# A change to a kernel

A Trainium2 kernel in raw Bass. Each change is traced through the code before it is run; then its result is given, and at the end why.

## The inputs

From the reference program:

~~~python
kernel_name = 'mk_macaron_d1_jaxref_r8_854fd5'
~~~

The reference program's inputs, by name, type and shape:

~~~text
L0_attn_x: float32 [8, 512, 128]
L0_attn_w_qkv: float32 [128, 192]
L0_attn_w_o: float32 [128, 128]
L0_ffn_w_gate: float32 [352, 128]
L0_ffn_w_up: float32 [352, 128]
L0_ffn_w_down: float32 [128, 352]
~~~

## The kernel

This version passes the check below. Parts that the changes do not touch are left out, as marked.

~~~python
import concourse.bass as bass
from concourse import mybir
from contextlib import ExitStack
def macaron_block(nc, x_in, w_qkv, w_o, w_gate, w_up, w_down, rope, out):
    F32, F32R, U32, I32 = mybir.dt.float32, mybir.dt.float32r, mybir.dt.uint32, mybir.dt.int32
    ALU = mybir.AluOpType
    ACT = mybir.ActivationFunctionType
    AX = mybir.AxisListType.X
    P = 128
    NB, T, D = x_in.shape
    NT = T // P
    FF = w_gate.shape[0]
    HD, G = 8, 4
    H = w_o.shape[0] // HD
    J = H // G
    HK = H + G
    QKV = w_qkv.shape[1]
    FC = -(-FF // P)
    FP = FC * P
    LAST = FF - (FC - 1) * P
    BLK = 16
    XB, HB = T // BLK * D // P, FF // BLK
    ROWS = 4 * HD
    ATT_SCALE = float(HD) ** -0.5
    UP = 2.0 ** 22
    FLOOR = 1.5 * UP
    MAGIC = 1597463007.0
    FIRST, END = -2, NB + 1
    LOOP = (2, NB - 2)
    def has(it):
        inner = not isinstance(it, int)
        return {
            "p1": inner or it <= NB - 3, "q": inner or -1 <= it <= NB - 2, "a": inner or 0 <= it < NB,
            "o": inner or 1 <= it <= NB, "f2": inner or it >= 2,
        }
    def linear(it, at):
        if isinstance(it, int):
            return at(it)
        step = at(LOOP[0] + 1) - at(LOOP[0])
        assert all(at(n + 1) - at(n) == step for n in range(LOOP[0], LOOP[1]))
        return it * step + (at(LOOP[0]) - LOOP[0] * step)
    def unit_slots(it):
        s, slots = has(it), {}
        if s["f2"]:
            slots |= {t: (2, it - 2, t) for t in range(NT)}
        if s["p1"]:
            slots |= {NT + t: (1, it + 2, t) for t in range(NT)}
        return slots
    def units(it):
        first = linear(it, lambda n: sum(len(unit_slots(m)) for m in range(FIRST, n)))
        found = {k: (first + n, *u) for n, (k, u) in enumerate(sorted(unit_slots(it).items()))}
        if isinstance(it, int) and it < LOOP[0]:
            return found, None
        if isinstance(it, int) and it > NB - 2:
            return found, (first - 1, 2, it - 3, NT - 1)
        return found, (first - 1, 1, it + 1, NT - 1)
    def ends_units(it):
        return isinstance(it, int) and (it < 1 or it == END)
    def misc_order(it):
        s = has(it)
        a, o, q, p = s["a"], s["o"], s["q"], s["p1"]
        return [name for there, name in (
            (a, "QT3"), (o, "PVT2"), (o, "PVT3"), (o, "OT"), (q, "XQT"), (o, "O"), (q, "QKV0"), (q, "QKV1"),
            (p, "X1T"), (a, "PVT0"), (a, "PVT1"), (o, "X2T"), (q, "KT"), (q, "QT0"), (q, "QT1"), (q, "QT2")) if there]
    def misc(it, name):
        base = linear(it, lambda n: sum(len(misc_order(m)) for m in range(FIRST, n)))
        return base + misc_order(it).index(name) + 1
    def misc_before(it, name):
        return misc(it - 1, name) if isinstance(it, int) else misc(it, name) - len(misc_order(it))
    def wait(eng, sem, value):
        if not isinstance(value, int) or value > 0:
            eng.wait_ge(sem, value)
    def wait_apart(eng, sem, value, passed):
        eng.wait_ge(sem, value)
        if not isinstance(value, int):
            eng.sem_inc(passed, 1)
    CHUNKS = [(0, 0, 2, 512), (0, 2, 2, 512), (1, 0, 2, 512), (1, 2, 2, 512), (2, 0, 4, 256), (3, 0, 4, 128)]
    NC = len(CHUNKS)
    READY = [2, 4, 5, 6]
    width = [T - P * kt for kt in range(NT)]
    poff = [J * sum(width[:kt]) for kt in range(NT)]
    PCOLS = J * sum(width)
    with ExitStack() as ctx:
        def sb(name, cols, dt=F32):
            return ctx.enter_context(nc.sbuf_tensor(name, [P, cols], dt))
        def sem(name):
            return ctx.enter_context(nc.semaphore(name))
        def sems(text):
            return [sem(name) for name in text.split()]
# ... lines 90 to 95 left out
        W = 3 * FP
# ... lines 97 to 102 left out
            def __init__(self, s, quantised=True):
                self.stats, self.mv = sb(s + "stats", NT * 6), sb(s + "mv", NT * 2)
                self.ve, self.rstd = sb(s + "ve", NT), sb(s + "rstd", NT)
                self.xn, self.xT = sb(s + "xn", T), sb(s + "xT", T)
                self.s_stats, self.s_mv, self.s_ve, self.s_rstd, self.s_xn = (
                    sem(s + n) for n in ("_stats", "_meanvar", "_vareps", "_rstd", "_normed"))
                if quantised:
                    self.max, self.scale, self.inv = sb(s + "max", XB), sb(s + "scale", XB), sb(s + "inv", XB)
                    self.a, self.abs, self.t, self.q, self.xq = (sb(s + n, T) for n in ("a", "abs", "t", "q", "xq"))
                    (self.s_max, self.s_scale, self.s_inv, self.s_a, self.s_abs, self.s_t, self.s_q, self.s_xq) = (
                        sem(s + n) for n in ("_max", "_scale", "_inv", "_scaled", "_abs", "_sum", "_code", "_quantised"))
        p1, p2, pq = Prep("p1"), Prep("p2"), Prep("pq", quantised=False)
# ... lines 115 to 118 left out
        R = HK * NT
        qk, sq, rc, rs, rot = (sb(n, R * HD) for n in ("qk", "sq", "rc", "rs", "rot"))
        qn, kn = sb("qn", NT * H * HD), sb("kn", NT * G * HD)
        ss, sv, y, yy, nrm, rinv = (sb(n, R) for n in ("ss", "sv", "y", "yy", "nrm", "rinv"))
        v_next = sb("v_next", NT * G * HD)
# ... lines 124 to 128 left out
        v_sb = sb("v_sb", NT * G * 32)
# ... lines 130 to 133 left out
        scores = ctx.enter_context(nc.psum_tensor("scores", [P, 2048], F32))
        pv_bank = ctx.enter_context(nc.psum_tensor("pv_bank", [P, 512], F32))
        bank_a = ctx.enter_context(nc.psum_tensor("bank_a", [P, 512], F32))
        bank_b = ctx.enter_context(nc.psum_tensor("bank_b", [P, 512], F32))
        misc_bank = ctx.enter_context(nc.psum_tensor("misc_bank", [P, 512], F32))
# ... lines 139 to 143 left out
        s_filled, s_evac = sems("misc_filled misc_evacuated")
        s_pool_passed, s_dve_passed = sems("pool_passed dve_passed")
# ... lines 146 to 149 left out
        s_ss, s_sq, s_nrm, s_rinv, s_rc, s_rs, s_rot, s_rn, s_hi, s_lo = sems(
            "qk_sumsq qk_squared newton qk_inv rope_cos rope_sin rotated qk_normed parts_high parts_low")
        s_k = [sem(f"kz_loaded{g}") for g in range(G)]
        s_v, s_score, s_exp, s_mask, s_pv, s_pve, s_rden, s_ox = sems(
            "v_ready scores_ready exp_ready probs_masked pv_done pv_evacuated rden_ready attention_added")
        NEWTON = 14
# ... lines 156 to 159 left out
        def run(eng, body):
            for it in range(FIRST, LOOP[0]):
                body(it)
            with eng.Fori(LOOP[0], LOOP[1]) as it:
                body(it)
            for it in range(LOOP[1], END + 1):
                body(it)
        @block.sync
        def _(sp):
# ... lines 169 to 183 left out
            def body(it):
                s, (mine, _) = has(it), units(it)
                if s["q"]:
                    sp.wait_ge(s_evac, misc(it, "KT"))
                    for g in range(G):
                        if s["a"]:
                            sp.wait_ge(s_score, it * (G * NC) + (g + 1) * NC)
                        for j in range(J):
                            sp.dma_start(kz[ROWS * j:ROWS * (j + 1), (J * g + j) * T:(J * g + j + 1) * T].bitcast(F32),
                                         kT[ROWS * g:ROWS * (g + 1), :].bitcast(F32)).then_inc(s_k[g], 16)
                if s["f2"]:
                    sp.wait_ge(s_x, mine[NT - 1][0] + 1)
                    sp.dma_start(out[bass.ds(it - 2, 1), :, :].rearrange("b (t p) d -> p (b t) d", p=P),
                                 xs(it - 2, 0, NT).rearrange("p (t d) -> p t d", d=D)).then_inc(s_stored, 16)
# ... lines 198 to 200 left out
        def _(pool):
# ... lines 202 to 206 left out
            pool.memset(half[:, :], -0.5).then_inc(s_const, 1)
            pool.memset(v_sb[:, :], 1.0).then_inc(s_const, 1)
            pool.memset(kz[:, :].bitcast(F32), 0.0).then_inc(s_const, 1)
            for n in range(2):
                pool.memset(hquant[n][:, FF:FP], 0.0).then_inc(s_const, 1)
            pool.wait_ge(s_const, 5)
            def rstd(p, b):
                pool.wait_ge(p.s_ve, b + 1)
                pool.tensor_tensor(p.rstd[:, :], p.ve[:, :], half[:, :], ALU.pow).then_inc(p.s_rstd, 1)
            def scale_x(p, b):
                pool.wait_ge(p.s_inv, b + 1)
                pool.tensor_tensor(blocks(p.a[:, :]), blocks(p.xn[:, :]), spread(p.inv[:, :], BLK),
                                   ALU.mult).then_inc(p.s_a, 1)
            def quantise_x(p, b):
                pool.wait_ge(p.s_q, b + 1)
                pool.tensor_tensor(blocks(p.xq[:, :]), blocks(p.q[:, :]), spread(p.scale[:, :], BLK),
                                   ALU.mult).then_inc(p.s_xq, 1)
            def scale_h(u):
                n, i = u[0], u[3] % 2
                pool.wait_ge(s_hinv, n + 1)
                pool.tensor_tensor(blocks(ha[i][:, :]), blocks(h[i][:, :]), spread(hinv[i][:, :], BLK),
                                   ALU.mult).then_inc(s_ha, 1)
            def quantise_h(u):
                n, i = u[0], u[3] % 2
                pool.wait_ge(s_hcode, n + 1)
                pool.tensor_tensor(blocks(hquant[i][:, 0:FF]), blocks(hq[i][:, :]), spread(hscale[i][:, :], BLK),
                                   ALU.mult).then_inc(s_hq, 1)
            def mask(it, g, kt):
                wait_apart(pool, s_exp, it * (G * NC) + g * NC + READY[kt], s_pool_passed)
                pr = probs[g % 2][:, poff[kt]:poff[kt] + J * width[kt]].rearrange("p (j n) -> p j n", j=J)[:, :, 0:P]
                pool.affine_select(out=pr, in_=pr, compare_op=ALU.is_ge, fill=0.0, base=0,
                                   pattern=[[0, J], [1, P]], channel_multiplier=-1).then_inc(s_mask, 1)
            def body(it):
                s, (mine, prev) = has(it), units(it)
                for k in range(8):
                    u = mine.get(k)
                    if u and prev:
                        quantise_h(prev)
                    if s["a"] and k == 1:
                        wait_apart(pool, s_evac, misc_before(it, "QKV1"), s_pool_passed)
                        if s["o"]:
                            wait_apart(pool, s_pv, it * (G * NT), s_pool_passed)
                        pool.tensor_copy(v_sb[:, :].rearrange("p (n r) -> p n r", r=32)[:, :, 0:HD],
                                         v_next[:, :].rearrange("p (n c) -> p n c", c=HD)).then_inc(s_v, 1)
                    if s["a"] and k % 2:
                        mask(it, k // 2, 1)
                    if k == 1 and s["p1"]:
                        scale_x(p1, it + 2)
                    if k == 2 and s["p1"]:
                        quantise_x(p1, it + 2)
                    if k == 4 and s["o"]:
                        scale_x(p2, it - 1)
                    if k == 5 and s["o"]:
                        quantise_x(p2, it - 1)
                    if k == 0 and s["p1"]:
                        rstd(p1, it + 2)
                    if k == 1 and s["q"]:
                        rstd(pq, it + 1)
                    if k == 3 and s["o"]:
                        rstd(p2, it - 1)
                    if u:
                        scale_h(u)
                        prev = u
                    if s["a"]:
                        for kt in ((2, 3) if k % 2 else (0,)):
                            mask(it, k // 2, kt)
                    if k == 4 and s["q"]:
                        rope_cosines(it)
                    if k == 5 and s["q"]:
                        rope_sines(it)
                if ends_units(it):
                    quantise_h(prev)
            four = lambda ap: ap.rearrange("p (t h c) -> p t h c", t=NT, c=HD)
            def table(n, lo, w):
                t = rope_sb[:, n * NT * HD:(n + 1) * NT * HD].rearrange("p (t c) -> p t c", c=HD)[:, :, lo:lo + w]
                return t.unsqueeze(2).to_broadcast([P, NT, HK, w])
            def rope_cosines(it):
                pool.wait_ge(s_rope, 16)
                pool.wait_ge(s_evac, misc(it, "QKV1"))
                pool.tensor_tensor(four(rc[:, :]), four(qk[:, :]), table(0, 0, HD), ALU.mult).then_inc(s_rc, 1)
            def rope_sines(it):
                b = it + 1
                for lo in (0, HD // 2):
                    hi = HD // 2 - lo
                    pool.tensor_tensor(four(rs[:, :])[:, :, :, lo:lo + HD // 2], four(qk[:, :])[:, :, :, hi:hi + HD // 2],
                                       table(1, lo, HD // 2), ALU.mult).then_inc(s_rs, 1)
                pool.wait_ge(s_rs, 2 * b + 2)
                pool.tensor_tensor(rot[:, :], rc[:, :], rs[:, :], ALU.add).then_inc(s_rot, 1)
            run(pool, body)
        @block.scalar
        def _(act):
            act.wait_ge(s_wa, 1)
            act.activation(wabs[:, :], wa[:, :], ACT.Abs, scale=UP).then_inc(s_wabs, 1)
            for n, (bank, dst) in enumerate(((bank_a, wgT), (bank_b, wuT), (misc_bank, wdT))):
                act.wait_ge(s_wT, n + 1)
                act.activation(dst[:, :], bank[:, 0:FP], ACT.Copy).then_inc(s_wevac, 1)
            def abs_h(u):
                n, i = u[0], u[3] % 2
                act.wait_ge(s_ha, n + 1)
                act.activation(habs[i][:, :], ha[i][:, :], ACT.Abs, scale=UP).then_inc(s_habs, 1)
            def tanh(u):
                n, i = u[0], u[3] % 2
                act.wait_ge(s_gate, n + 1)
                act.activation(th[i][:, :], bank_a[:, 0:FF], ACT.Tanh, scale=0.5).then_inc(s_th, 1)
            def evac_hT(u):
                n, i = u[0], u[3] % 2
                act.wait_ge(s_hT, n + 1)
                act.activation(hT[i][:, :], bank_a[:, 0:FP], ACT.Copy).then_inc(s_hTe, 1)
            def abs_x(p, b):
                act.wait_ge(p.s_a, b + 1)
                act.activation(p.abs[:, :], p.a[:, :], ACT.Abs, scale=UP).then_inc(p.s_abs, 1)
            def evac(it, name, dst):
                act.wait_ge(s_filled, misc(it, name))
                act.activation(dst, misc_bank[:, :], ACT.Copy).then_inc(s_evac, 1)
            def exps(it, n):
                g, (kt, j0, nj, step) = n // NC, CHUNKS[n % NC]
                act.wait_ge(s_score, it * (G * NC) + n + 1)
                wait(act, s_pv, it * (G * NT) + (g - 2) * NT + kt + 1)
                src = scores[:, (n % 2) * 1024:(n % 2) * 1024 + nj * step].rearrange("p (j n) -> p j n", j=nj)[:, :, 0:width[kt]]
                at = poff[kt] + j0 * width[kt]
                dst = probs[g % 2][:, at:at + nj * width[kt]].rearrange("p (j n) -> p j n", j=nj)
                act.activation(dst, src, ACT.Exp, scale=ATT_SCALE).then_inc(s_exp, 1)
            def evac_pv(it, g):
                act.wait_ge(s_pv, it * (G * NT) + (g + 1) * NT)
                act.activation(pv_sb[g % 2][:, :], pv_bank[:, :], ACT.Copy).then_inc(s_pve, 1)
            def evac_qkv(it, half_):
                act.wait_ge(s_filled, misc(it, f"QKV{half_}"))
                wait(act, s_v, it + 1)
                n = NT // 2
                src = misc_bank[:, 0:n * QKV].rearrange("p (t c) -> p t c", t=n)
                act.activation(qk[:, :].rearrange("p (t c) -> p t c", t=NT)[:, n * half_:n * half_ + n, :],
                               src[:, :, 0:HK * HD], ACT.Copy)
                act.activation(v_next[:, :].rearrange("p (t c) -> p t c", t=NT)[:, n * half_:n * half_ + n, :],
                               src[:, :, HK * HD:QKV], ACT.Copy).then_inc(s_evac, 1)
            def square_qk(it):
                act.wait_ge(s_evac, misc(it, "QKV1"))
                act.activation(sq[:, :], qk[:, :], ACT.Square).then_inc(s_sq, 1)
            def evac_kT(it):
                for g in range(G):
                    wait(act, s_k[g], (it + 1) * (16 * J))
                evac(it, "KT", kT[:, :])
            def evac_qT(it, g):
                evac(it, f"QT{g}", qT[:, g * T:(g + 1) * T])
            def body(it):
                s, (mine, prev) = has(it), units(it)
                for k in range(8):
                    u = mine.get(k)
                    if u and prev:
                        abs_h(prev)
                    if u:
                        tanh(u)
                    if k == 2 and s["o"]:
                        evac(it, "OT", oT[:, :])
                    if k == 3 and s["q"]:
                        evac_qkv(it, 0)
                    if k == 7 and s["q"]:
                        evac_kT(it)
                    if s["a"]:
                        exps(it, 3 * k)
                    if k == 2 and s["q"]:
                        evac(it, "XQT", pq.xT[:, :])
                    if k == 3 and s["q"]:
                        evac_qkv(it, 1)
                        square_qk(it)
                    if k == 6 and s["o"]:
                        evac(it, "X2T", p2.xT[:, :])
                    if k == 7 and s["q"]:
                        evac_qT(it, 0)
                    if u and prev:
                        evac_hT(prev)
                    if s["a"]:
                        exps(it, 3 * k + 1)
                    if k == 0 and s["a"]:
                        evac_qT(it, 3)
                    if k == 1 and s["p1"]:
                        abs_x(p1, it + 2)
                    if k == 3 and s["p1"]:
                        evac(it, "X1T", p1.xT[:, :])
                    if k == 4 and s["o"]:
                        abs_x(p2, it - 1)
                    if k == 7 and s["q"]:
                        evac_qT(it, 1)
                    if s["a"]:
                        exps(it, 3 * k + 2)
                    if k == 0 and s["o"]:
                        evac_pv(it - 1, G - 1)
                    if k in (2, 4, 6) and s["a"]:
                        evac_pv(it, k // 2 - 1)
                    if u:
                        prev = u
                if s["q"]:
                    evac_qT(it, 2)
                if ends_units(it):
                    abs_h(prev)
                    evac_hT(prev)
            run(act, body)
        @block.vector
        def _(dve):
            def stats(p, b):
                for t in range(NT):
                    dve.bn_stats(p.stats[:, 6 * t:6 * t + 6], xs(b, t)).then_inc(p.s_stats, 1)
                    yield
                wait_apart(dve, p.s_stats, b * NT + NT, s_dve_passed)
                for t in range(NT):
                    dve.bn_aggr(p.mv[:, 2 * t:2 * t + 2], p.stats[:, 6 * t:6 * t + 6]).then_inc(p.s_mv, 1)
                yield
                dve.wait_ge(p.s_mv, b * NT + NT)
                dve.tensor_scalar(p.ve[:, :].unsqueeze(2), p.mv[:, :].rearrange("p (t c) -> p t c", c=2)[:, :, 1:2],
                                  1e-5, None, ALU.add).then_inc(p.s_ve, 1)
                yield
            def normalise(p, b):
                dve.wait_ge(p.s_rstd, b + 1)
                for t in range(NT):
                    dve.tensor_scalar(p.xn[:, t * D:t * D + D], xs(b, t), p.mv[:, 2 * t:2 * t + 1], p.rstd[:, t:t + 1],
                                      ALU.subtract, ALU.mult).then_inc(p.s_xn, 1)
            def block_scales(src, mx, scale, inv, s_max, s_scale, s_inv, n, floor):
                dve.tensor_reduce(mx, blocks(src), axis=AX, op=ALU.max, apply_absolute_value=True).then_inc(s_max, 1)
                yield
                dve.wait_ge(s_max, n)
                dve.tensor_scalar(scale, mx, 1.0 / 6.0, floor, ALU.mult, ALU.max).then_inc(s_scale, 1)
                yield
                dve.wait_ge(s_scale, n)
                dve.reciprocal(inv, scale).then_inc(s_inv, 1)
                yield
            def codes(a, ab, t, q, s_abs, s_t, s_q, n):
                dve.wait_ge(s_abs, n)
                dve.scalar_tensor_tensor(out=t, in0=ab, scalar=FLOOR, in1=a, op0=ALU.max, op1=ALU.add).then_inc(s_t, 1)
                yield
                dve.wait_ge(s_t, n)
                dve.scalar_tensor_tensor(out=q, in0=ab, scalar=FLOOR, in1=t, op0=ALU.max, op1=ALU.subtract,
                                         reverse1=True).then_inc(s_q, 1)
                yield
            def alone(steps):
                for _ in steps:
                    pass
            def together(steps, fill):
                for _ in steps:
                    next(fill, None)
            dve.wait_ge(s_wload, 16 * 5)
            alone(block_scales(wraw[:, :], wmax[:, :], wscale[:, :], winv[:, :], s_wmax, s_wscale, s_winv, 1, 1e-12))
            dve.wait_ge(s_winv, 1)
            dve.tensor_tensor(blocks(wa[:, :]), blocks(wraw[:, :]), spread(winv[:, :], BLK), ALU.mult).then_inc(s_wa, 1)
            alone(codes(wa[:, :], wabs[:, :], wt[:, :], wraw[:, :], s_wabs, s_wt, s_wcode, 1))
            dve.wait_ge(s_wcode, 1)
            dve.tensor_tensor(blocks(wq[:, :]), blocks(wraw[:, :]), spread(wscale[:, :], BLK), ALU.mult).then_inc(s_wq, 1)
            def scales(p, b):
                dve.wait_ge(p.s_xn, b * NT + NT)
                yield from block_scales(p.xn[:, :], p.max[:, :], p.scale[:, :], p.inv[:, :], p.s_max, p.s_scale, p.s_inv,
                                        b + 1, 1e-12)
            def x_codes(p, b):
                yield from codes(p.a[:, :], p.abs[:, :], p.t[:, :], p.q[:, :], p.s_abs, p.s_t, p.s_q, b + 1)
            def hidden(u):
                n, i = u[0], u[3] % 2
                dve.wait_ge(s_th, n + 1)
                dve.scalar_tensor_tensor(out=h1[:, :], in0=th[i][:, :], scalar=1.0, in1=bank_a[:, 0:FF], op0=ALU.add,
                                         op1=ALU.mult).then_inc(s_gread, 1)
                yield
                dve.wait_ge(s_up, n + 1)
                dve.wait_ge(s_gread, n + 1)
                dve.tensor_tensor(h[i][:, :], h1[:, :], bank_b[:, 0:FF], ALU.mult).then_inc(s_uread, 1)
                yield
                dve.wait_ge(s_uread, n + 1)
                yield from block_scales(h[i][:, :], hmax[i][:, :], hscale[i][:, :], hinv[i][:, :], s_hmax, s_hscale, s_hinv, n + 1, 2e-12)
            def hidden_codes(u):
                n, i = u[0], u[3] % 2
                yield from codes(ha[i][:, :], habs[i][:, :], hsum[:, :], hq[i][:, :], s_habs, s_hsum, s_hcode, n + 1)
            def add_ffn(u):
                n, _, b, t = u
                dve.wait_ge(s_down, n + 1)
                dve.scalar_tensor_tensor(out=xs(b, t), in0=bank_b[:, 0:D], scalar=0.25, in1=xs(b, t), op0=ALU.mult,
                                         op1=ALU.add).then_inc(s_x, 1)
            def norm_pv(it, b, g):
                dve.wait_ge(s_filled, misc(it, f"PVT{g}"))
                src = misc_bank[:, :].rearrange("p (n c) -> p n c", c=32)
                dve.reciprocal(rden[:, :].unsqueeze(2), src[:, :, HD:HD + 1]).then_inc(s_rden, 1)
                dve.wait_ge(s_rden, b * G + g + 1)
                dst = o_tok[:, :].rearrange("p (t c) -> p t c", t=NT)[:, :, g * J * HD:(g + 1) * J * HD]
                dve.tensor_tensor(dst.rearrange("p t (j c) -> p t j c", c=HD),
                                  src.rearrange("p (t j) c -> p t j c", j=J)[:, :, :, 0:HD],
                                  rden[:, :].rearrange("p (t j) -> p t j", j=J).unsqueeze(3).to_broadcast([P, NT, J, HD]),
                                  ALU.mult).then_inc(s_evac, 1)
            def l2_norms(b):
                base = b * NEWTON
# ... lines 490 to 501 left out
                dve.tensor_scalar(y[:, :].bitcast(I32), y[:, :].bitcast(I32), -1.0, MAGIC, ALU.mult,
                                  ALU.add).then_inc(s_nrm, 1)
                yield
                for n in range(3):
                    dve.wait_ge(s_nrm, base + 3 * n + 3)
                    dve.tensor_tensor(yy[:, :], y[:, :], y[:, :], ALU.mult).then_inc(s_nrm, 1)
                    yield
                    dve.wait_ge(s_nrm, base + 3 * n + 4)
                    dve.scalar_tensor_tensor(out=yy[:, :], in0=yy[:, :], scalar=-0.5, in1=sv[:, :], op0=ALU.mult,
                                             op1=ALU.mult).then_inc(s_nrm, 1)
                    yield
                    dve.wait_ge(s_nrm, base + 3 * n + 5)
                    dve.scalar_tensor_tensor(out=y[:, :], in0=yy[:, :], scalar=1.5, in1=y[:, :], op0=ALU.add,
                                             op1=ALU.mult).then_inc(s_nrm, 1)
                    yield
                yield
                dve.wait_ge(s_nrm, base + 12)
                dve.tensor_tensor(nrm[:, :], ss[:, :], y[:, :], ALU.mult).then_inc(s_nrm, 1)
                yield
                dve.wait_ge(s_nrm, base + 13)
                dve.tensor_scalar(nrm[:, :], nrm[:, :], 1e-10, None, ALU.add).then_inc(s_nrm, 1)
                yield
                dve.wait_ge(s_nrm, base + NEWTON)
                dve.reciprocal(rinv[:, :], nrm[:, :]).then_inc(s_rinv, 1)
                yield
            def qk_parts(it):
                b = it + 1
                dve.wait_ge(s_rot, b + 1)
                dve.wait_ge(s_rinv, b + 1)
                heads = rot[:, :].rearrange("p (t h c) -> p t h c", t=NT, c=HD)
                inv = rinv[:, :].rearrange("p (t h) -> p t h", t=NT)
                for dst, lo, n in ((qn, 0, H), (kn, H, G)):
                    dve.tensor_tensor(dst[:, :].rearrange("p (t h c) -> p t h c", t=NT, c=HD), heads[:, :, lo:lo + n, :],
                                      inv[:, :, lo:lo + n].unsqueeze(3).to_broadcast([P, NT, n, HD]),
                                      ALU.mult).then_inc(s_rn, 1)
                    yield
                dve.wait_ge(s_rn, 2 * b + 2)
                twice = lambda ap: ap.rearrange("p (n c) -> p n c", c=HD).unsqueeze(2).to_broadcast([P, ap.shape[1] // HD, 2, HD])
                qp = qparts[:, :].rearrange("p (n r s c) -> p n r s c", r=2, s=2, c=HD)
                kp = kparts[:, :].rearrange("p (n s r c) -> p n s r c", s=2, r=2, c=HD)
                qh, ql, kh, kl = qp[:, :, :, 0, :], qp[:, :, :, 1, :], kp[:, :, 0, :, :], kp[:, :, 1, :, :]
                dve.tensor_copy(qh, twice(qn[:, :])).then_inc(s_hi, 1)
                yield
                dve.tensor_copy(kh, twice(kn[:, :])).then_inc(s_hi, 1)
                yield
                dve.wait_ge(s_hi, 2 * b + 2)
                dve.tensor_tensor(ql, twice(qn[:, :]), qh.bitcast(F32), ALU.subtract).then_inc(s_lo, 1)
                yield
                dve.tensor_tensor(kl, twice(kn[:, :]), kh.bitcast(F32), ALU.subtract).then_inc(s_lo, 1)
                yield
            def add_attention(it):
                dve.wait_ge(s_filled, misc(it, "O"))
                dve.tensor_tensor(xs(it - 1, 0, NT), misc_bank[:, :], xs(it - 1, 0, NT), ALU.add).then_inc(s_evac, 1)
            def body(it):
                s, (mine, prev) = has(it), units(it)
                nothing = iter(())
                norms = l2_norms(it + 1) if s["q"] else nothing
                for k in range(8):
                    u = mine.get(k)
                    fill = nothing
                    if k == 0 and s["p1"]:
                        if isinstance(it, int) and it == FIRST:
                            dve.wait_ge(s_x0, 16)
                        else:
                            wait_apart(dve, s_xrest, 16 * (NB - 1), s_dve_passed)
                        fill = stats(p1, it + 2)
                    if k == 1 and s["q"]:
                        wait_apart(dve, s_x, x1_done(it), s_dve_passed)
                        fill = stats(pq, it + 1)
                    if k == 2 and s["p1"]:
                        fill = x_codes(p1, it + 2)
                    if k == 3 and s["o"]:
                        wait_apart(dve, s_evac, misc(it, "O"), s_dve_passed)
                        fill = stats(p2, it - 1)
                    if k in (4, 5) and s["q"]:
                        fill = norms
                    if k == 6 and s["q"]:
                        fill = qk_parts(it)
                    if u and prev:
                        together(hidden_codes(prev), fill)
                    if u:
                        together(hidden(u), fill)
                    if k != 4:
                        alone(fill)
                    if k == 0 and s["o"]:
                        norm_pv(it, it - 1, 2)
                    if k == 0 and s["p1"]:
                        normalise(p1, it + 2)
                        alone(scales(p1, it + 2))
                    if k == 1 and s["o"]:
                        norm_pv(it, it - 1, 3)
                    if k == 1 and s["q"]:
                        normalise(pq, it + 1)
                    if k == 2 and s["o"]:
                        add_attention(it)
                    if k == 3 and s["o"]:
                        normalise(p2, it - 1)
                        alone(scales(p2, it - 1))
                    if k == 4 and s["a"]:
                        norm_pv(it, it, 0)
                    if k == 5 and s["a"]:
                        norm_pv(it, it, 1)
                    if k == 5 and s["o"]:
                        alone(x_codes(p2, it - 1))
                    if u and prev:
                        add_ffn(prev)
                    if u:
                        prev = u
                if ends_units(it):
                    alone(hidden_codes(prev))
                    add_ffn(prev)
            def x1_done(it):
                def at(n):
                    first = sum(len(unit_slots(m)) for m in range(FIRST, n - 1))
                    return first + sorted(unit_slots(n - 1)).index(2 * NT - 1) + 1
                return linear(it, at)
            run(dve, body)
        @block.tensor
        def _(pe):
# ... lines 621 to 628 left out
            def begin_misc(it, name):
                wait(pe, s_evac, misc(it, name) - 1)
            def gate(u, nth):
                n, stage, b, t = u
                wait(pe, *((s_hTe, n), (s_gread, n), (s_hTe, n - 1))[nth])
                pe.matmul(bank_a[:, 0:FF], (p1, p2)[stage - 1].xT[:, t * P:(t + 1) * P], wgT[:, 0:FF], start=True,
                          stop=True).then_inc(s_gate, 1)
            def up(u, nth):
                n, stage, b, t = u
                wait(pe, *((s_x, n), (s_uread, n), (s_x, n - 1))[nth])
                pe.matmul(bank_b[:, 0:FF], (p1, p2)[stage - 1].xT[:, t * P:(t + 1) * P], wuT[:, 0:FF], start=True,
                          stop=True).then_inc(s_up, 1)
            def transpose_h(u, after):
                n, i = u[0], u[3] % 2
                pe.wait_ge(s_hq, n + 1)
                if after:
                    pe.wait_ge(s_gread, n + 2)
                for c in range(FC):
                    ins = pe.transpose(bank_a[:, c * P:(c + 1) * P], hquant[i][:, c * P:(c + 1) * P], ident[:, :])
                ins.then_inc(s_hT, 1)
            def down(u, after):
                n, i = u[0], u[3] % 2
                pe.wait_ge(s_hTe, n + 1)
                if after:
                    pe.wait_ge(s_uread, n + 2)
                for c in range(FC):
                    rows = P if c < FC - 1 else LAST
                    ins = pe.matmul(bank_b[:, 0:D], hT[i][0:rows, c * P:(c + 1) * P], wdT[0:rows, c * P:(c + 1) * P],
                                    start=c == 0, stop=c == FC - 1)
                ins.then_inc(s_down, 1)
            def score(it, n):
                g, (kt, j0, nj, step) = n // NC, CHUNKS[n % NC]
                wait(pe, s_exp, it * (G * NC) + n - 1)
                if n % NC == 0:
                    pe.wait_ge(s_evac, misc(it, "QT3") if g == G - 1 else misc_before(it, f"QT{g}"))
                    pe.wait_ge(s_k[g], (it + 1) * (16 * J))
                for m in range(nj):
# ... lines 666 to 670 left out
            def pv(it, g, kt):
                pe.wait_ge(s_mask, it * (G * NT) + g * NT + kt + 1)
                if kt == 0:
                    wait(pe, s_pve, it * G + g)
                    if g == 0:
                        pe.wait_ge(s_v, it + 1)
                for j in range(J):
                    at = poff[kt] + j * width[kt]
                    ins = pe.matmul(pv_bank[32 * j:32 * j + 32, kt * P:T], v_sb[:, (kt * G + g) * 32:(kt * G + g) * 32 + 32],
                                    probs[g % 2][:, at:at + width[kt]], start=kt == 0, stop=kt == NT - 1,
                                    skip_group_check=True)
                ins.then_inc(s_pv, 1)
            def misc_transposes(it, name, source):
                begin_misc(it, name)
                for t in range(NT):
                    ins = pe.transpose(misc_bank[:, t * P:(t + 1) * P], source(t), ident[:, :])
                ins.then_inc(s_filled, 1)
            def tiles(buf):
                return lambda t: buf[:, t * P:(t + 1) * P]
            def pv_tokens(it, b, g):
                pe.wait_ge(s_pve, b * G + g + 1)
                misc_transposes(it, f"PVT{g}", tiles(pv_sb[g % 2]))
            def q_source(g):
                at = lambda t: (t * H + J * g) * ROWS
                return lambda t: qparts[:, at(t):at(t) + J * ROWS].bitcast(F32)
            def k_source(t):
                return kparts[:, t * G * ROWS:(t + 1) * G * ROWS].bitcast(F32)
            def output_product(it):
                begin_misc(it, "O")
                pe.wait_ge(s_wo, 16)
                for t in range(NT):
                    ins = pe.matmul(misc_bank[:, t * D:(t + 1) * D], oT[:, t * P:(t + 1) * P], wo_sb[:, :],
                                    start=True, stop=True, skip_group_check=True)
                ins.then_inc(s_filled, 1)
            def qkv_product(it, part):
                begin_misc(it, f"QKV{part}")
                pe.wait_ge(s_wqkv, 16)
                for n in range(NT // 2):
                    t = part * (NT // 2) + n
                    ins = pe.matmul(misc_bank[:, n * QKV:(n + 1) * QKV], pq.xT[:, t * P:(t + 1) * P],
                                    wqkv_sb[:, :], start=True, stop=True, skip_group_check=True)
                ins.then_inc(s_filled, 1)
            def work(it, s, k, place):
                at = (k, place)
                if at == (0, 1) and s["a"]:
                    misc_transposes(it, "QT3", q_source(3))
                if at == (0, 2) and s["o"]:
                    pv_tokens(it, it - 1, 2)
                if at == (1, 0) and s["o"]:
                    pv_tokens(it, it - 1, 3)
                if at == (1, 2) and s["o"]:
                    misc_transposes(it, "OT", tiles(o_tok))
                if at == (2, 0) and s["q"]:
                    pe.wait_ge(pq.s_xn, (it + 2) * NT)
                    misc_transposes(it, "XQT", tiles(pq.xn))
                if at == (2, 1) and s["o"]:
                    output_product(it)
                if at == (2, 2) and s["q"]:
                    qkv_product(it, 0)
                if at == (3, 0) and s["q"]:
                    qkv_product(it, 1)
                if at == (3, 1) and s["p1"]:
                    pe.wait_ge(p1.s_xq, it + 3)
                    misc_transposes(it, "X1T", tiles(p1.xq))
                if at == (4, 1) and s["a"]:
                    pv_tokens(it, it, 0)
                if at == (5, 0) and s["a"]:
                    pv_tokens(it, it, 1)
                if at == (6, 0) and s["o"]:
                    pe.wait_ge(p2.s_xq, it)
                    misc_transposes(it, "X2T", tiles(p2.xq))
                if at == (6, 2) and s["q"]:
                    pe.wait_ge(s_lo, 2 * (it + 1) + 2)
                    misc_transposes(it, "KT", k_source)
                if k == 7 and s["q"]:
                    misc_transposes(it, f"QT{place}", q_source(place))
            def body(it):
                s, (mine, prev) = has(it), units(it)
                nth = 2 if prev else 0
                for k in range(8):
                    u = mine.get(k)
                    g = k // 2
                    if k == 0 and s["f2"]:
                        pe.wait_ge(s_evac, misc_before(it, "X2T"))
                    if k == NT and s["p1"]:
                        pe.wait_ge(s_evac, misc(it, "X1T"))
                    if u:
                        gate(u, nth)
                    if s["a"]:
                        score(it, 3 * k)
                    if u:
                        up(u, nth)
                        nth = min(nth + 1, 2)
                    if k == 0 and s["o"]:
                        pv(it - 1, G - 1, 2)
                    elif k in (2, 4, 6) and s["a"]:
                        pv(it, g - 1, 2)
                    elif k % 2 and s["a"]:
                        pv(it, g, 0)
                    work(it, s, k, 0)
                    if u and prev:
                        transpose_h(prev, True)
                    if s["a"]:
                        score(it, 3 * k + 1)
                    if k == 0 and s["o"]:
                        pv(it - 1, G - 1, 3)
                    elif k in (2, 4, 6) and s["a"]:
                        pv(it, g - 1, 3)
                    elif k % 2 and s["a"]:
                        pv(it, g, 1)
                    work(it, s, k, 1)
                    if s["a"]:
                        score(it, 3 * k + 2)
                    if u and prev:
                        down(prev, True)
                    if u:
                        prev = u
                    work(it, s, k, 2)
                if ends_units(it):
                    transpose_h(prev, False)
                    down(prev, False)
            run(pe, body)
_INS = ["L0_attn_x", "L0_attn_w_qkv", "L0_attn_w_o", "L0_ffn_w_gate", "L0_ffn_w_up", "L0_ffn_w_down"]
def _rope_table(tokens, head, theta=10000.0):
    import numpy as np
    half = head // 2
    inv = (1.0 / np.float32(theta) ** (np.arange(half, dtype=np.float32) / np.float32(half))).astype(np.float32)
    ang = np.arange(tokens, dtype=np.float32)[:, None] * inv[None, :]
    cos, sin = np.cos(ang).astype(np.float32), np.sin(ang).astype(np.float32)
    tables = np.stack([np.concatenate([cos, cos], 1), np.concatenate([-sin, sin], 1)])
    return np.ascontiguousarray(tables.reshape(2, tokens // 128, 128, head).transpose(2, 0, 1, 3).reshape(128, -1))
def kernel(**inputs):
# ... lines 803 to 807 left out
    for name in _INS:
        a = np.ascontiguousarray(inputs[name])
        arrays[f"in_{name}"] = a
        args.append(nc.dram_tensor(f"in_{name}", a.shape, mybir.dt.from_np(a.dtype), kind="ExternalInput").ap())
    shape = arrays["in_L0_attn_x"].shape
    arrays["in_rope"] = _rope_table(shape[1], 8)
    args.append(nc.dram_tensor("in_rope", arrays["in_rope"].shape, mybir.dt.float32, kind="ExternalInput").ap())
    args.append(nc.dram_tensor("out_0", shape, mybir.dt.float32, kind="ExternalOutput").ap())
# ... lines 816 to 819 left out
~~~

## The check

Each version is built for the chip and then run in the instruction-level simulator with its race detector on. The run must end, and the outputs must be finite and agree with the reference within bounds. A version can fail by a data race, a semaphore race, a deadlock, NaN or inf, wrong values, a read of memory that it has not written, or a refusal by the build. The simulator fills memory that was never written with NaN and refuses most reads of bytes that still belong to an earlier tile.

## Change 1, to the kernel above

~~~diff
--- before.py
+++ after.py
@@ -1,6 +1,7 @@
 import concourse.bass as bass
 from concourse import mybir
 from contextlib import ExitStack
+from itertools import chain
 def macaron_block(nc, x_in, w_qkv, w_o, w_gate, w_up, w_down, rope, out):
     F32, F32R, U32, I32 = mybir.dt.float32, mybir.dt.float32r, mybir.dt.uint32, mybir.dt.int32
     ALU = mybir.AluOpType
@@ -60,8 +61,8 @@
         s = has(it)
         a, o, q, p = s["a"], s["o"], s["q"], s["p1"]
         return [name for there, name in (
-            (a, "QT3"), (o, "PVT2"), (o, "PVT3"), (o, "OT"), (q, "XQT"), (o, "O"), (q, "QKV0"), (q, "QKV1"),
-            (p, "X1T"), (a, "PVT0"), (a, "PVT1"), (o, "X2T"), (q, "KT"), (q, "QT0"), (q, "QT1"), (q, "QT2")) if there]
+            (a, "QT3"), (o, "PVT2"), (o, "PVT3"), (o, "OT"), (o, "O"), (q, "XQT"), (q, "QKV0"), (p, "X1T"),
+            (q, "QKV1"), (a, "PVT0"), (a, "PVT1"), (o, "X2T"), (q, "KT"), (q, "QT0"), (q, "QT1"), (q, "QT2")) if there]
     def misc(it, name):
         base = linear(it, lambda n: sum(len(misc_order(m)) for m in range(FIRST, n)))
         return base + misc_order(it).index(name) + 1
@@ -242,38 +243,38 @@
                     u = mine.get(k)
                     if u and prev:
                         quantise_h(prev)
-                    if s["a"] and k == 1:
-                        wait_apart(pool, s_evac, misc_before(it, "QKV1"), s_pool_passed)
-                        if s["o"]:
-                            wait_apart(pool, s_pv, it * (G * NT), s_pool_passed)
-                        pool.tensor_copy(v_sb[:, :].rearrange("p (n r) -> p n r", r=32)[:, :, 0:HD],
-                                         v_next[:, :].rearrange("p (n c) -> p n c", c=HD)).then_inc(s_v, 1)
                     if s["a"] and k % 2:
                         mask(it, k // 2, 1)
-                    if k == 1 and s["p1"]:
-                        scale_x(p1, it + 2)
-                    if k == 2 and s["p1"]:
-                        quantise_x(p1, it + 2)
-                    if k == 4 and s["o"]:
-                        scale_x(p2, it - 1)
-                    if k == 5 and s["o"]:
-                        quantise_x(p2, it - 1)
-                    if k == 0 and s["p1"]:
-                        rstd(p1, it + 2)
-                    if k == 1 and s["q"]:
-                        rstd(pq, it + 1)
-                    if k == 3 and s["o"]:
-                        rstd(p2, it - 1)
                     if u:
                         scale_h(u)
                         prev = u
                     if s["a"]:
                         for kt in ((2, 3) if k % 2 else (0,)):
                             mask(it, k // 2, kt)
+                    if s["a"] and k == 0:
+                        wait_apart(pool, s_evac, misc_before(it, "QKV1"), s_pool_passed)
+                        if s["o"]:
+                            wait_apart(pool, s_pv, it * (G * NT), s_pool_passed)
+                        pool.tensor_copy(v_sb[:, :].rearrange("p (n r) -> p n r", r=32)[:, :, 0:HD],
+                                         v_next[:, :].rearrange("p (n c) -> p n c", c=HD)).then_inc(s_v, 1)
+                    if k == 0 and s["p1"]:
+                        rstd(p1, it + 2)
+                    if k == 1 and s["q"]:
+                        rstd(pq, it + 1)
+                    if k == 1 and s["p1"]:
+                        scale_x(p1, it + 2)
+                    if k == 2 and s["p1"]:
+                        quantise_x(p1, it + 2)
+                    if k == 3 and s["o"]:
+                        rstd(p2, it - 1)
                     if k == 4 and s["q"]:
                         rope_cosines(it)
+                    if k == 4 and s["o"]:
+                        scale_x(p2, it - 1)
                     if k == 5 and s["q"]:
                         rope_sines(it)
+                    if k == 5 and s["o"]:
+                        quantise_x(p2, it - 1)
                 if ends_units(it):
                     quantise_h(prev)
             four = lambda ap: ap.rearrange("p (t h c) -> p t h c", t=NT, c=HD)
@@ -357,19 +358,17 @@
                         tanh(u)
                     if k == 2 and s["o"]:
                         evac(it, "OT", oT[:, :])
-                    if k == 3 and s["q"]:
-                        evac_qkv(it, 0)
+                    if k == 4 and s["q"]:
+                        evac_qkv(it, 1)
+                        square_qk(it)
                     if k == 7 and s["q"]:
                         evac_kT(it)
                     if s["a"]:
                         exps(it, 3 * k)
-                    if k == 2 and s["q"]:
-                        evac(it, "XQT", pq.xT[:, :])
+                    if k == 2 and s["p1"]:
+                        abs_x(p1, it + 2)
                     if k == 3 and s["q"]:
-                        evac_qkv(it, 1)
-                        square_qk(it)
-                    if k == 6 and s["o"]:
-                        evac(it, "X2T", p2.xT[:, :])
+                        evac_qkv(it, 0)
                     if k == 7 and s["q"]:
                         evac_qT(it, 0)
                     if u and prev:
@@ -378,12 +377,14 @@
                         exps(it, 3 * k + 1)
                     if k == 0 and s["a"]:
                         evac_qT(it, 3)
-                    if k == 1 and s["p1"]:
-                        abs_x(p1, it + 2)
                     if k == 3 and s["p1"]:
                         evac(it, "X1T", p1.xT[:, :])
-                    if k == 4 and s["o"]:
+                    if k == 2 and s["q"]:
+                        evac(it, "XQT", pq.xT[:, :])
+                    if k == 5 and s["o"]:
                         abs_x(p2, it - 1)
+                    if k == 6 and s["o"]:
+                        evac(it, "X2T", p2.xT[:, :])
                     if k == 7 and s["q"]:
                         evac_qT(it, 1)
                     if s["a"]:
@@ -419,6 +420,7 @@
                 for t in range(NT):
                     dve.tensor_scalar(p.xn[:, t * D:t * D + D], xs(b, t), p.mv[:, 2 * t:2 * t + 1], p.rstd[:, t:t + 1],
                                       ALU.subtract, ALU.mult).then_inc(p.s_xn, 1)
+                    yield
             def block_scales(src, mx, scale, inv, s_max, s_scale, s_inv, n, floor):
                 dve.tensor_reduce(mx, blocks(src), axis=AX, op=ALU.max, apply_absolute_value=True).then_inc(s_max, 1)
                 yield
@@ -530,7 +532,7 @@
                 dve.wait_ge(s_rinv, b + 1)
                 heads = rot[:, :].rearrange("p (t h c) -> p t h c", t=NT, c=HD)
                 inv = rinv[:, :].rearrange("p (t h) -> p t h", t=NT)
-                for dst, lo, n in ((qn, 0, H), (kn, H, G)):
+                for dst, lo, n in ((kn, H, G), (qn, 0, H)):
                     dve.tensor_tensor(dst[:, :].rearrange("p (t h c) -> p t h c", t=NT, c=HD), heads[:, :, lo:lo + n, :],
                                       inv[:, :, lo:lo + n].unsqueeze(3).to_broadcast([P, NT, n, HD]),
                                       ALU.mult).then_inc(s_rn, 1)
@@ -540,14 +542,14 @@
                 qp = qparts[:, :].rearrange("p (n r s c) -> p n r s c", r=2, s=2, c=HD)
                 kp = kparts[:, :].rearrange("p (n s r c) -> p n s r c", s=2, r=2, c=HD)
                 qh, ql, kh, kl = qp[:, :, :, 0, :], qp[:, :, :, 1, :], kp[:, :, 0, :, :], kp[:, :, 1, :, :]
+                dve.tensor_copy(kh, twice(kn[:, :])).then_inc(s_hi, 1)
+                yield
                 dve.tensor_copy(qh, twice(qn[:, :])).then_inc(s_hi, 1)
                 yield
-                dve.tensor_copy(kh, twice(kn[:, :])).then_inc(s_hi, 1)
-                yield
                 dve.wait_ge(s_hi, 2 * b + 2)
+                dve.tensor_tensor(kl, twice(kn[:, :]), kh.bitcast(F32), ALU.subtract).then_inc(s_lo, 1)
+                yield
                 dve.tensor_tensor(ql, twice(qn[:, :]), qh.bitcast(F32), ALU.subtract).then_inc(s_lo, 1)
-                yield
-                dve.tensor_tensor(kl, twice(kn[:, :]), kh.bitcast(F32), ALU.subtract).then_inc(s_lo, 1)
                 yield
             def add_attention(it):
                 dve.wait_ge(s_filled, misc(it, "O"))
@@ -565,15 +567,21 @@
                         else:
                             wait_apart(dve, s_xrest, 16 * (NB - 1), s_dve_passed)
                         fill = stats(p1, it + 2)
+                    if k == 1 and s["p1"]:
+                        fill = normalise(p1, it + 2)
                     if k == 1 and s["q"]:
                         wait_apart(dve, s_x, x1_done(it), s_dve_passed)
-                        fill = stats(pq, it + 1)
-                    if k == 2 and s["p1"]:
-                        fill = x_codes(p1, it + 2)
+                        fill = chain(fill, stats(pq, it + 1))
+                    if k == 2 and s["q"]:
+                        fill = normalise(pq, it + 1)
                     if k == 3 and s["o"]:
                         wait_apart(dve, s_evac, misc(it, "O"), s_dve_passed)
                         fill = stats(p2, it - 1)
-                    if k in (4, 5) and s["q"]:
+                    if k == 4 and s["o"]:
+                        fill = normalise(p2, it - 1)
+                    if k == 4 and s["q"]:
+                        fill = chain(fill, norms)
+                    if k == 5 and s["q"]:
                         fill = norms
                     if k == 6 and s["q"]:
                         fill = qk_parts(it)
@@ -583,19 +591,22 @@
                         together(hidden(u), fill)
                     if k != 4:
                         alone(fill)
+                    elif s["o"] and not u:
+                        for _ in range(NT):
+                            next(fill)
+                    if u and prev:
+                        add_ffn(prev)
                     if k == 0 and s["o"]:
                         norm_pv(it, it - 1, 2)
-                    if k == 0 and s["p1"]:
-                        normalise(p1, it + 2)
+                    if k == 1 and s["p1"]:
                         alone(scales(p1, it + 2))
                     if k == 1 and s["o"]:
                         norm_pv(it, it - 1, 3)
-                    if k == 1 and s["q"]:
-                        normalise(pq, it + 1)
+                    if k == 2 and s["p1"]:
+                        alone(x_codes(p1, it + 2))
                     if k == 2 and s["o"]:
                         add_attention(it)
-                    if k == 3 and s["o"]:
-                        normalise(p2, it - 1)
+                    if k == 4 and s["o"]:
                         alone(scales(p2, it - 1))
                     if k == 4 and s["a"]:
                         norm_pv(it, it, 0)
@@ -603,8 +614,6 @@
                         norm_pv(it, it, 1)
                     if k == 5 and s["o"]:
                         alone(x_codes(p2, it - 1))
-                    if u and prev:
-                        add_ffn(prev)
                     if u:
                         prev = u
                 if ends_units(it):
@@ -720,28 +729,30 @@
                     pv_tokens(it, it - 1, 3)
                 if at == (1, 2) and s["o"]:
                     misc_transposes(it, "OT", tiles(o_tok))
-                if at == (2, 0) and s["q"]:
+                if at == (2, 0) and s["o"]:
+                    output_product(it)
+                if at == (2, 1) and s["q"]:
                     pe.wait_ge(pq.s_xn, (it + 2) * NT)
                     misc_transposes(it, "XQT", tiles(pq.xn))
-                if at == (2, 1) and s["o"]:
-                    output_product(it)
-                if at == (2, 2) and s["q"]:
+                if at == (3, 0) and s["q"]:
                     qkv_product(it, 0)
-                if at == (3, 0) and s["q"]:
-                    qkv_product(it, 1)
                 if at == (3, 1) and s["p1"]:
                     pe.wait_ge(p1.s_xq, it + 3)
                     misc_transposes(it, "X1T", tiles(p1.xq))
+                if at == (3, 2) and s["q"]:
+                    qkv_product(it, 1)
                 if at == (4, 1) and s["a"]:
                     pv_tokens(it, it, 0)
                 if at == (5, 0) and s["a"]:
                     pv_tokens(it, it, 1)
-                if at == (6, 0) and s["o"]:
+                if at == (6, 1) and s["o"]:
                     pe.wait_ge(p2.s_xq, it)
                     misc_transposes(it, "X2T", tiles(p2.xq))
                 if at == (6, 2) and s["q"]:
+                    pe.wait_ge(s_lo, 2 * (it + 1) + 1)
+                    misc_transposes(it, "KT", k_source)
+                if at == (7, 0) and s["q"]:
                     pe.wait_ge(s_lo, 2 * (it + 1) + 2)
-                    misc_transposes(it, "KT", k_source)
                 if k == 7 and s["q"]:
                     misc_transposes(it, f"QT{place}", q_source(place))
             def body(it):
~~~

### Trace

1. The diff in order, without judgement.
- `from itertools import chain`: a new host-side name.
- `misc_order`: O now precedes XQT, and X1T now precedes QKV1. This shifts the `s_filled`/`s_evac` numbers for `misc_bank`.
- Pool `body`: the `v_sb` copy moves from k=1 to the end of k=0. `rstd`, `scale_x` and `quantise_x` move after `scale_h` and the masks.
- ACT `body`: QKV1 evacuation and `square_qk` go to k=4, QKV0 to after the first exps of k=3, `abs_x(p1)` to k=2, XQT later in k=2, `abs_x(p2)` to k=5, X2T later in k=6.
- `normalise` yields once per tile.
- `qk_parts`: kn before qn, kh before qh, kl before ql (`s_rn`, `s_hi`, `s_lo`).
- DVE `body`: `normalise` becomes fill at k=1 (p1), k=2 (pq) and k=4 (p2). `x_codes(p1)` runs alone at k=2. `add_ffn(prev)` moves from the end of a slot to just after the fill.
- PE `work`: O at (2,0), XQT at (2,1), QKV0 at (3,0), QKV1 at (3,2), X2T at (6,1). KT waits for `2 * (it + 1) + 1`, and the QTs for the second count.

2. Does PE issue in the new `misc_order`? PE gives (0,1) QT3, (0,2) PVT2, (1,0) PVT3, (1,2) OT, (2,0) O, (2,1) XQT, (3,0) QKV0, (3,1) X1T, (3,2) QKV1, (4,1) PVT0, (5,0) PVT1, (6,1) X2T, (6,2) KT, then QT0 to QT2. This equals the list. Each begins with `wait(pe, s_evac, misc(it, name) - 1)`, so an occupant starts only after its predecessor in the list is evacuated.

3. Pool's v copy at k=0. It waits for `misc_before(it, "QKV1")` and `s_pv` at `it * (G * NT)`. The last pv of group 3 of it-1 issues in PE's k=0 and waits for masks that pool made in the previous trip. `pv(it, 0, 0)` at k=1 still waits for `s_v` at it+1. ACT's `wait(act, s_v, it + 1)` still keeps `v_next` from being overwritten before the copy. No cycle here.

4. `rstd(p1)` now follows that copy at k=0, and DVE uses it at k=1 through the first `next` of `normalise(p1, it + 2)`, whose first line is `dve.wait_ge(p.s_rstd, b + 1)`. Pool's k=0 needs `s_hinv` from DVE's k=0, exps of k=0 and the previous pv, and nothing from DVE's k=1. Closed.

5. ACT's QKV1 at k=4: PE fills it at (3,2), before slot 4. PVT0 at (4,1) waits for that evacuation, and ACT reaches it after `abs_h` and `tanh`, which need pool's k=3 and PE's gate of k=4. Both are issued earlier. `rope_cosines` in pool's k=4 waits for the same evacuation. `gate` at k=4 still waits for `misc(it, "X1T")`. Closed.

6. KT's wait on `s_lo`. With b=it+1, kl is now the first increment, 2b+1, and ql the second, 2b+2. Both are DVE instructions on one FIFO engine, so the first count is kl's. At it=-1 the wait is 1, which kl gives. QT0 at (7,0) waits for 2, ql's. kn and qn are both covered by `s_rn` at 2b+2 before the copies. Closed by `pe.wait_ge(s_lo, 2 * (it + 1) + 2)` at (7,0).

7. The yields at k=4. With a unit in the slot, `hidden(u)` yields five times (1 + 1 + 3), so at least the four tiles of `normalise(p2)` are issued before `scales(p2, it - 1)`. With no unit, `for _ in range(NT): next(fill)` issues them. So `p.s_xn` reaches b*NT+NT. The inner lines of `l2_norms` are partly left out; the order around it does not depend on them.

8. The moved `add_ffn(prev)`, slot by slot. It waits for `s_down` at n+1, which PE gives in `down(prev, True)`. In PE's body `down` comes after `work(it, s, k, 1)` and after the third score, but before `work(it, s, k, 2)`. The question for each slot: does anything at place 0 or 1 of the same k need a DVE instruction that now follows `add_ffn`?
- k=0: place 1 is QT3, which needs the previous trip's QT2 evacuation by ACT. PVT2 is at place 2, after `down`. No cycle.
- k=1: place 0 is PVT3, needing PVT2's evacuation, which `norm_pv(it, it - 1, 2)` gave in DVE's k=0. OT is at place 2. No cycle.

9. k=2 in the first trip with units there, it=2. `has(2)` gives f2, a, o and q, and the slots 0..3 hold stage-2 units. prev at k=2 is the unit of k=1; call its number n.
PE: (2,0) `output_product`, which waits for OT's evacuation by ACT at the start of k=2; this is met, since OT was filled at (1,2) once DVE had evacuated PVT3. Then `transpose_h(prev, True)`, `score`, `pv`, then (2,1): `pe.wait_ge(pq.s_xn, (it + 2) * NT)` and `misc_transposes(it, "XQT", ...)`, whose `begin_misc` waits for `s_evac` at misc(XQT)-1, equal to misc(O).
The increment that brings `s_evac` to misc(O) is in `add_attention`: `xs(it - 1, 0, NT), ALU.add).then_inc(s_evac, 1)`.
DVE at k=2: `together(hidden_codes(prev), fill)`, `together(hidden(u), fill)`, `alone(fill)`, so `pq.s_xn` is met. Then `add_ffn(prev)` with `dve.wait_ge(s_down, n + 1)`. Only later come `x_codes(p1)` and `add_attention(it)`.

10. Could `s_down` reach n+1 some other way? It is incremented once per unit, by `down`, and unit n's `down` is PE's k=2 call, after XQT. Could another engine supply the O evacuation? `misc` numbers it once, and evacuations later in the list need PE to fill them first, so none can run ahead. PE therefore stands at XQT waiting for DVE's `add_attention`, and DVE stands at `add_ffn` waiting for PE's `down`, which lies behind XQT in PE's program. Neither queue passes a waiting instruction: the Trainium skill's PSUM page calls the VectorE queue strict FIFO and says matmuls start in program order. In the earlier code `add_ffn` was last in the slot, after `add_attention`, so the loop was open. The cycle holds for every schedule.

11. Slots 3 to 6, briefly. k=3: QKV0 and X1T come before `down`; they need XQT's and QKV0's evacuations by ACT, and `p1.s_xq` from pool's k=2, fed by DVE's k=2. k=4: PVT0 needs only QKV1's evacuation. k=5: PVT1 needs PVT0's evacuation from DVE's k=4. k=6: X2T needs pool's k=5 and PVT1's evacuation from DVE's k=5. None of these closes a cycle.

12. Does anything fail before it=2? Trips -2 to 1 hold no unit at k=2, so `if u and prev` is false there and `add_attention` runs freely in it=1. `normalise`, `scales`, `abs_x` and `x_codes` follow one another through semaphores in each trip. `add_ffn` of it=1's last unit falls at k=0 of it=2, ahead of `x1_done(2)` at k=1. No earlier fault is seen.

13. Weighing: the cross wait at k=2 of it=2, between `add_ffn` on the Vector engine and XQT on the Tensor engine, is certain and is met first. The forecast is a run that stops there with instructions waiting on each other.

Verdict before the run: it deadlocks (chance of passing: 3 in 100).

### Result

The version deadlocked.

~~~text
DeadlockException: Deadlock detected!
simulate(): machine quiescent with 16 timeline(s) still parked — deadlock:
  Core 0: PE waits for ACT, ACT waits for PE.
  The program has branches, so an instruction said to be still to come may never run.
  Core 0: PE is stuck at I-4241 (Matmult, kernel.py:695): misc_evacuated (Sem153) is 40 and must be >= 41. ACT I-1138 (Activation, kernel.py:321) adds 1 on each pass of its loop, and ACT is stuck in that loop at I-1212; 43 more instructions would add to it.
  Core 0: ACT is stuck at I-1212 (Activation, kernel.py:321): misc_filled (Sem152) is 41 and must be >= 42. PE I-4099 (Matmult, kernel.py:695) adds 1 on
~~~

## Trying a fix

Steps 9 and 10 found it: `misc_evacuated` is 40 (OT) and XQT needs 41, O's evacuation by `add_attention`. ACT's `misc_filled` wait for 42 is XQT's fill. The cut message omits DVE at `add_ffn`. The evacuation must precede `add_ffn`; other slots close.

~~~diff
--- before.py
+++ after.py
@@ -595,4 +595,6 @@
                         for _ in range(NT):
                             next(fill)
+                    if k == 2 and s["o"]:
+                        add_attention(it)
                     if u and prev:
                         add_ffn(prev)
@@ -605,6 +607,4 @@
                     if k == 2 and s["p1"]:
                         alone(x_codes(p1, it + 2))
-                    if k == 2 and s["o"]:
-                        add_attention(it)
                     if k == 4 and s["o"]:
                         alone(scales(p2, it - 1))
~~~

PE fills O at (2,0), before the transposes, so `add_attention` can run before `add_ffn`; its increment opens XQT, and `down` follows. `x_codes(p1)` stays after `add_ffn`, and its `abs_x` input needs only slot 1 work. The two additions touch different blocks of x, and no count changes. The risk left is a race hidden by the deadlock, perhaps against the left-out lines of `l2_norms` or from the reordered semaphore waits. Chance of passing: 80 in 100.

The patched version passed the check.

The pass confirms that putting `add_attention(it)` ahead of `add_ffn(prev)` opens the wait, and no race showed in the simulator; nothing was run on a chip. It cures the fault and keeps the early `add_ffn` elsewhere; in slot 2 that call now stands behind `add_attention(it)`, whose wait for O's fill closes no cycle, since PE fills O ahead of `down`. The forecast's "needs only slot 1 work" is false: ACT reaches `abs_x(p1, it + 2)` after `tanh(u)` and `exps(it, 3 * k)` of slot 2. By the code, XQT at (2,2), after `down`, would also serve, so the forecast's "must precede" holds only while XQT stays at (2,1).

## Why change 1 failed

The rule is from the code: a wait must not precede, on its own queue, the increment that its partner needs before it can give the awaited count. Before the change `add_ffn(prev)` ended the slot, and O stood at (2,1) with its next occupant, QKV0, at place 2, after `down`. By the Trainium skill's PSUM page, with its strict VectorE FIFO and in-order matmuls, a chip would hang too (not run).

The trace in hindsight. The deadlock forecast was right, and steps 9 and 10 decided it. The message's counts are those of trip 2, which bears out step 12: no earlier trip stops. Step 8's finding that slots 0 and 1 close no cycle agrees with the run getting past PVT3 and OT. Step 11's later slots were not reached in trip 2; the patched version keeps their lines and passes the simulator. Step 7 met the partly left-out `l2_norms` and said so, without leaning on it. Step 11's "needs only" for PVT0 is too strong: `pv_tokens` also waits for `s_pve`, which ACT's `evac_pv(it, 0)` gives in its k=2, so no cycle follows.

To carry over. When a change reorders work within a slot on two in-order engines, list for each moved wait which increments now stand behind it on its own queue, and check that the partner engine needs none of them, directly or through another engine, before it gives the awaited count.
